# A change to a kernel

A Trainium2 kernel in raw Bass. Each change is traced through the code before it is run; then its result is given, and at the end why.

## The inputs

The reference program's inputs, by name, type and shape:

~~~text
x: float32 [64, 64, 128]
ctx_1024: float32 [64, 64, 128]
mask_BxS2_bk0: bool [64, 64]
L0_attn_params: float32 [16, 36]
L0_attn_Wv: float32 [128, 128]
L0_attn_bv: float32 [128]
L0_attn_Wo: float32 [128, 128]
L0_attn_bo: float32 [128]
L0_xattn_W_Q: float32 [128, 1024]
L0_xattn_W_K: float32 [128, 1024]
L0_xattn_W_V: float32 [128, 1024]
L0_xattn_W_O: float32 [1024, 128]
L0_ffn_Wqkv: float32 [6, 128, 3072]
L0_ffn_q_scale: float32 [6, 64]
L0_ffn_k_scale: float32 [6, 64]
L0_ffn_Wo: float32 [6, 1024, 128]
L0_ffn_ln_g: float32 [6, 128]
L0_ffn_ln_b: float32 [6, 128]
L0_ffn_W1: float32 [6, 128, 682]
L0_ffn_b1: float32 [6, 682]
L0_ffn_W2: float32 [6, 341, 128]
L0_ffn_b2: float32 [6, 128]
~~~

## The kernel

This version passes the check below. Parts that the changes do not touch are left out, as marked.

~~~python
import numpy as np
from contextlib import ExitStack
import concourse.bass as bass
from concourse import mybir
FP32, BF16, I32, U8 = mybir.dt.float32, mybir.dt.bfloat16, mybir.dt.int32, mybir.dt.uint8
ALU = mybir.AluOpType
ACT = mybir.ActivationFunctionType
AX = mybir.AxisListType
BATCH, SEQ, DIM = 64, 64, 128
TILES = BATCH * SEQ // 128
HEADS, PAIRS = 16, 8
HD = 64
# ... lines 13 to 16 left out
FF_CHUNKS = [(c * 128, min(128, FF - c * 128)) for c in range(3)]
# ... lines 18 to 22 left out
def at_least(eng, sem, value):
    if not isinstance(value, int) or value > 0:
        eng.wait_ge(sem, value)
# ... lines 26 to 41 left out
def capped(value, most):
    return min(value, most) if isinstance(value, int) else value
def flat(ap):
    return ap.rearrange("p a b -> p (a b)")
def build(nc, x, ctx_in, mask, params, wvT, bv, woT_a, bo, wq, wk, wv, wo_x, wqkv, q_scale, k_scale, wo,
          ln_gT, ln_bT, w1, b1T, w2, b2, c_ident, c_shift, c_causal, c_rot, c_heads8, out):
    es = ExitStack()
    with es:
# ... lines 50 to 67 left out
        m.identb = sb("identb", [128, 128], BF16)
        m.causalb = sb("causalb", [128, 512], BF16)
# ... lines 70 to 119 left out
        m.bank = [es.enter_context(nc.psum_tensor(f"bank{n}", [128, 512], FP32)) for n in range(8)]
# ... lines 121 to 135 left out
def setup(nc, sem, m):
    dma, dmac = sem("setup_dma"), sem("setup_tril_zero")
    cast, zeroed, made = sem("setup_cast"), sem("setup_zeroed"), sem("setup_made")
# ... lines 139 to 148 left out
    for side in range(2):
        for c, (at, rows) in enumerate(FF_CHUNKS):
            loads.append((m.b1col[0:rows, side, c, :], m.b1T[side * FF + at:side * FF + at + rows, :]))
    half = HD // 2
    for n, s in enumerate((m.q_scale, m.k_scale)):
        wide = s.rearrange("l (a d) -> a l d", a=1)
        loads.append((m.scales[:, n, 0, :, :], wide.to_broadcast([128, DEPTH, HD])))
        for to, frm in ((0, half), (half, 0)):
            loads.append((m.scales[:, n, 1, :, to:to + half],
                          wide[:, :, frm:frm + half].to_broadcast([128, DEPTH, half])))
    with nc.Block() as block:
# ... lines 160 to 191 left out
        def _(dve):
            dve.wait_ge(dma, 16 * len(loads))
            dve.tensor_copy(m.identb[:, :], m.ident[:, :]).then_inc(cast, 1)
            dve.tensor_copy(m.causalb[:, :], m.causal).then_inc(cast, 1)
            dve.tensor_scalar(m.maskb[:, :], m.mask8[:, :].bitcast(U8), MASKED, None, ALU.mult).then_inc(cast, 1)
            for n in range(2):
                for frm in range(2):
                    for s, to in ((0, frm), (1, 1 - frm)):
                        at = slice(to * half, (to + 1) * half)
                        dve.tensor_tensor(m.tables[:, :, n, frm, s, :], m.scales[:, n, s, :, at],
                                          m.rot[:, n, s, at].unsqueeze(1).to_broadcast([128, DEPTH, half]), ALU.mult)
            dve.wait_ge(tril_done, 16 * SD)
            dve.tensor_tensor(m.trilbd[:, :].rearrange("p (h j) -> p h j", j=SD),
                              m.tril[:, :].unsqueeze(1).to_broadcast([128, HEADS, SD]),
                              m.heads8[:, :].unsqueeze(2).to_broadcast([128, HEADS, SD]), ALU.mult).then_inc(made, 1)
# ... lines 207 to 220 left out
        def _(pe):
            pe.wait_ge(made, 1)
            pe.transpose(m.bank[0][:, 0:128], m.trilbd[:, :], m.ident[:, :]).then_inc(tril_copied, 1)
            pe.wait_ge(made, 2)
            pe.matmul(m.bank[1][:, 0:128], m.trilT[:, :], m.trilT[:, :], start=True, stop=True).then_inc(tril_copied, 1)
        @block.scalar
        def _(act):
            act.wait_ge(tril_copied, 1)
            act.activation(m.trilT[:, :], m.bank[0][:, 0:128], ACT.Copy).then_inc(made, 1)
            act.wait_ge(tril_copied, 2)
            act.activation(m.wqk[:, :], m.bank[1][:, 0:128], ACT.Copy).then_inc(made, 1)
def finish(nc, sem, m):
# ... lines 233 to 236 left out
    with nc.Block() as block:
        @block.vector
        def _(dve):
            for c in range(parts):
                part = slice(c * n, (c + 1) * n)
                dve.tensor_tensor(m.X[:, part, :], m.X[:, part, :], m.Y[:, part, :], ALU.add).then_inc(summed, 1)
        @block.sync
        def _(sp):
            for c in range(parts):
                part = slice(c * n, (c + 1) * n)
# ... lines 247 to 258 left out
def load_second_ff(sp, m, l, par):
    at, rows = FF_CHUNKS[2]
    sp.dma_start(m.W2[:, par, 0:2 * DIM].rearrange("p (c n) -> p c n", n=DIM),
                 m.w2[l, 0:at, :].rearrange("(c p) n -> p c n", p=128)).then_inc(m.w_2, 16)
    sp.dma_start(m.W2[0:rows, par, 2 * DIM:3 * DIM], m.w2[l, at:FF, :]).then_inc(m.w_2, 16)
    sp.dma_start(m.W2[rows:rows + 1, par, 2 * DIM:3 * DIM], m.b2[l:l + 1, :]).then_inc(m.w_2, 16)
def self_attention(nc, sem, m):
    N = TILES
# ... lines 267 to 271 left out
    s.qk = sem("self_qk")
# ... lines 273 to 305 left out
    with nc.Block() as block:
# ... lines 307 to 319 left out
        def _(pe):
            mm = nc.tensor.matmul
            def out_projection(t):
                pe.wait_ge(s.ot_copied, t + 1)
                mm(b[4][:, 0:128], OT[:, 0:128], m.woT_sb[:, :], start=True, stop=False)
                mm(b[4][:, 0:128], m.ones[:, :], m.borow[:, :], start=False, stop=True).then_inc(s.wo, 1)
            def queries_keys(t, par):
                pe.wait_ge(s.pre_copied, t + 1)
                at_least(pe, s.qT, 2 * t)
                mm(b[0][:, 0:128], m.wqk[:, :], xsT[par], start=True, stop=True).then_inc(s.qk, 1)
            def values(t, par):
                at_least(pe, s.v_copied, t)
                mm(b[6][:, 0:128], xsT[par], m.wvT_sb[:, :], start=True, stop=False)
                mm(b[6][:, 0:128], m.ones[:, :], m.bvrow[:, :], start=False, stop=True).then_inc(s.v, 1)
            def scores(t, par):
# ... lines 335 to 337 left out
                for j in range(2):
                    for n in range(8):
                        hp, bb = 4 * j + n // 2, n % 2
                        last = mm(b[4 + j][:, n * 64:(n + 1) * 64], flat(qTbd[:, hp, bb, :, :]),
                                  kT[:, bb * 64:bb * 64 + 64], start=True, stop=True)
# ... lines 343 to 350 left out
            def head_outputs(i, par):
                t = i - 2
                pe.wait_ge(s.v_copied, capped(i, N))
                pe.wait_ge(s.pt_copied, 4 * (t + 1))
                for h in range(HEADS):
                    probs = flat(m.PTbd[:, h, :, :])
                    last = mm(b[6][:, 0:128], V[par][:, h * DIM:(h + 1) * DIM], probs,
# ... lines 358 to 389 left out
        def _(act):
# ... lines 391 to 398 left out
            def probs_out(t, j):
                act.wait_ge(s.pt, 2 * t + j + 1)
                for bb in range(2):
                    rows = slice(64 * bb, 64 * bb + 64)
                    copy(m.PTbd[rows, 8 * j:8 * j + 8, bb, :],
# ... lines 404 to 430 left out
        def _(dve):
# ... lines 432 to 441 left out
            def row_sums(i, j):
                heads = slice(8 * j, 8 * j + 8)
# ... lines 444 to 462 left out
            def turn(i, par, pre, head, mid, tail):
# ... lines 464 to 466 left out
                if head:
                    dve.wait_ge(s.qk, i + 1)
                    at_least(dve, s.scores, 2 * i)
                    for bb in range(2):
                        tt(qTbd[:, :, bb, :, :],
                           b[0][:, bb * 64:(bb + 1) * 64].unsqueeze(1).unsqueeze(1).to_broadcast([128, PAIRS, 2, SEQ]),
# ... lines 473 to 510 left out
def cross_attention(nc, sem, m):
    N = TILES
    b = m.bank
    S_BANK, QT_BANK, KT_BANK = (b[0], b[3]), (b[1], b[2]), (b[0], b[3])
    V_BANK, PT_BANK, PV_BANK = (b[5], b[1]), (b[6], b[7]), (b[2], b[4])
# ... lines 516 to 522 left out
    s.q, s.q_copied, s.k, s.k_copied = pair("q"), pair("q_copied"), pair("k"), pair("k_copied")
# ... lines 524 to 532 left out
    with nc.Block() as block:
# ... lines 534 to 540 left out
        def _(pe):
            mm = nc.tensor.matmul
# ... lines 543 to 550 left out
            def out_projection(t):
                if exists(t):
                    pe.wait_ge(s.o_copied[0], t + 1)
                    pe.wait_ge(s.o_copied[1], t + 1)
                    for c in range(PAIRS):
                        at = (c % 2) * 512 + c // 2 * 128
                        last = mm(OUT[:, 0:128], m.OT[:, t % 2, at:at + 128], WO[:, c * 128:(c + 1) * 128],
                                  start=(c == 0), stop=(c == PAIRS - 1))
                    last.then_inc(s.wo, 1)
            def queries(t, j):
                if exists(t):
# ... lines 562 to 566 left out
                    for n in range(4):
                        at = j * 512 + n * 128
                        last = mm(QT_BANK[j][:, n * 128:(n + 1) * 128], WQ[:, at:at + 128], m.xsT[:, t % 2, :],
                                  start=True, stop=True)
                    last.then_inc(s.q[j], 1)
            def keys(t, j):
                if exists(t):
                    at_least(pe, s.less[j], t)
                    for n in range(4):
                        at = j * 512 + n * 128
                        last = mm(KT_BANK[j][:, n * 128:(n + 1) * 128], WK[:, at:at + 128], m.ctxT[:, t % 2, :],
                                  start=True, stop=True)
                    last.then_inc(s.k[j], 1)
            def probs_turned(t, j):
                if exists(t):
# ... lines 582 to 584 left out
                    for n in range(4):
                        at = j * 512 + n * 128
                        last = turned(PT_BANK[j][:, n * 128:(n + 1) * 128], m.P[:, t % 2, at:at + 128])
                    last.then_inc(s.p_turned[j], 1)
            def scores(t):
                if exists(t):
                    for j in range(2):
                        pe.wait_ge(s.q_copied[j], t + 1)
# ... lines 593 to 595 left out
                    crossed = ((0, 0), (1, 1), (0, 1), (1, 0))
                    for a, bb in crossed:
                        half, seq = slice(64 * a, 64 * a + 64), 2 * t + bb
                        row = m.maskb[half, seq * SEQ:(seq + 1) * SEQ]
                        mm(S_BANK[a][64 * bb:64 * bb + 64, :], m.identb[half, half],
                           row.unsqueeze(1).to_broadcast([64, PAIRS, SEQ]), start=True, stop=False)
                    for hp in range(PAIRS):
                        for a, bb in crossed:
                            head, at = slice(64 * a, 64 * a + 64), hp * 128 + bb * 64
                            last = mm(S_BANK[a][64 * bb:64 * bb + 64, hp * 64:(hp + 1) * 64], m.qT[head, t % 2, at:at + 64],
                                      m.kT[head, t % 2, at:at + 64], start=False, stop=hp == PAIRS - 1)
                            if hp == PAIRS - 1 and (a, bb) in ((0, 1), (1, 0)):
                                last.then_inc(s.scores, 1)
            def head_outputs(t):
                if exists(t):
# ... lines 611 to 613 left out
                    for j in range(4):
                        for bb in range(2):
                            for e, a in ((0, 0), (1, 1), (0, 1), (1, 0)):
                                rows, head = slice(64 * e, 64 * e + 64), slice(64 * a, 64 * a + 64)
                                vals, probs = bb * 512 + j * 128 + a * 64, (4 * a + j) * 128 + bb * 64
                                last = mm(PV_BANK[e][head, j * 128 + bb * 64:j * 128 + bb * 64 + 64],
                                          m.V[rows, t % 2, vals:vals + 64], m.PT[rows, t % 2, probs:probs + 64],
                                          start=True, stop=True)
                                if j == 3 and bb == 1 and (e, a) in ((0, 1), (1, 0)):
                                    last.then_inc(s.o, 1)
            def values(t, bb):
                if exists(t):
                    cols = WV.rearrange("p (j e n) -> p e j n", e=2, n=128)
                    for e in range(2):
                        last = mm(V_BANK[bb][64 * e:64 * e + 64, :], m.ctxT[:, t % 2, bb * 64:bb * 64 + 64],
                                  cols[:, e, :, :], start=True, stop=True)
                    last.then_inc(s.v[bb], 1)
# ... lines 631 to 644 left out
        def _(act):
# ... lines 646 to 651 left out
            def queries_out(t, j):
                if exists(t):
                    act.wait_ge(s.q[j], t + 1)
                    copy(m.qT[:, t % 2, j * 512:(j + 1) * 512], QT_BANK[j][:, :]).then_inc(s.q_copied[j], 1)
# ... lines 656 to 659 left out
            def values_out(t, bb):
                if exists(t):
                    act.wait_ge(s.v[bb], t + 1)
                    copy(m.V[:, t % 2, bb * 512:(bb + 1) * 512], V_BANK[bb][:, :]).then_inc(s.v_copied[bb], 1)
# ... lines 664 to 697 left out
        def _(dve):
# ... lines 699 to 701 left out
            def less_maximum(t, a):
                if exists(t):
                    mx = m.mx[:, 8 * a:8 * a + 8]
                    dve.wait_ge(s.scores, 2 * t + 2)
                    nc.vector.tensor_reduce(mx, by_head(S_BANK[a][:, :]), AX.X, ALU.max).then_inc(s.mx[a], 1)
                    dve.wait_ge(s.mx[a], t + 1)
                    tt(by_head(m.P[:, t % 2, a * 512:(a + 1) * 512]), by_head(S_BANK[a][:, :]),
# ... lines 709 to 734 left out
        def _(pool):
# ... lines 736 to 742 left out
            def inverse_deviation(t):
                if exists(t):
                    one = slice(t % 2, t % 2 + 1)
# ... lines 746 to 757 left out
QUERIES, KEYS = 0, 1
# ... lines 759 to 762 left out
def inside(t, n):
    return not isinstance(t, int) or 0 <= t < n
def filling(t, n):
    return isinstance(t, int) and t < n
def draining(t, n):
    return isinstance(t, int) and t >= n
def local(nc, sem, m):
    N = TILES * DEPTH
    b = m.bank
    QK_BANK = {(QUERIES, 0): 1, (KEYS, 1): 0, (QUERIES, 1): 4, (KEYS, 0): 3}
    TURNED_IN, TURNED_OUT = b[3], b[6]
    KT_BANK, QT_BANK, V_BANK = (b[2], b[1]), (b[4], b[7]), (b[6], b[5])
    S_BANK, PT_BANK, PV_BANK = (b[2], b[1]), (b[5], b[7]), (b[5], b[2])
# ... lines 776 to 780 left out
    s.qk, s.squared, s.rotated = sem("local_qk"), sem("local_squared"), sem("local_rotated")
# ... lines 782 to 784 left out
    s.q_turned, s.q_copied = sem("local_q_turned"), sem("local_q_copied")
    s.v, s.v_copied = sem("local_v"), sem("local_v_copied")
    s.scores, s.mx, s.less = sem("local_scores"), sem("local_mx"), sem("local_less")
    s.scaled, s.probs, s.row_sum = sem("local_scaled"), sem("local_probs"), sem("local_row_sum")
    s.inverse, s.normal = sem("local_inverse"), sem("local_normal")
    s.p_turned, s.p_copied = sem("local_p_turned"), sem("local_p_copied")
    s.o, s.o_copied, s.wo, s.y1 = sem("local_o"), sem("local_o_copied"), sem("local_wo"), sem("local_y1")
    s.stats, s.var, s.vare, s.pow, s.rstd = (sem("local_stats"), sem("local_var"), sem("local_vare"), sem("local_pow"),
                                             sem("local_rstd"))
    s.xn, s.xn_turned, s.xn_copied = sem("local_xn"), sem("local_xn_turned"), sem("local_xn_copied")
    s.ff, s.gelu, s.h, s.w2, s.y = sem("local_ff"), sem("local_gelu"), sem("local_h"), sem("local_w2"), sem("local_y")
    held = sem("local_held")
    def tile_of(buf, t):
        return flat(buf[:, bass.ds(t % TILES, 1), :])
    def layer(t):
        return t // TILES
    with nc.Block() as block:
        @block.sync
        def _(sp):
            def shifted(dst, ready, k, t):
                one = bass.ds(t % TILES, 1)
                sp.dma_start(dst[:, k, 0:64], flat(m.Y[:, one, 0:64])).then_inc(ready, 16)
                sp.dma_start(dst[1:64, k, 64:128], flat(m.Y[0:63, one, 64:128])).then_inc(ready, 16)
                sp.dma_start(dst[65:128, k, 64:128], flat(m.Y[64:127, one, 64:128])).then_inc(ready, 16)
            def layer_input(t, k, l):
                if inside(t, N):
                    at_least(sp, s.x_turned, t - 1)
                    hold(sp, held)
                    if isinstance(t, int) or l > 0:
                        at_least(sp, s.y, t - TILES + 1)
                    hold(sp, held)
                    shifted(m.ystat, s.ystat[k % 2], k % 2, t)
            def ff_input(t, k):
                if inside(t, N):
                    sp.wait_ge(s.y1, t + 1)
                    hold(sp, held)
                    at_least(sp, s.xn, t - 1)
                    hold(sp, held)
                    shifted(m.ys, s.ys[k % 2], k % 2, t)
            def turn(i, k, l):
                layer_input(i + 1, k + 1, l)
                ff_input(i - 5, k - 5)
            layer_input(0, 0, 0)
            for l in range(DEPTH):
                first = l * TILES
                for n in range(10):
                    turn(first + n, n, l)
                    if n == 5 and l > 0:
                        sp.wait_ge(s.ff, 3 * first)
                        load_first_ff(sp, m, l)
                    if l + 1 < DEPTH:
                        if 2 <= n < 6:
                            at_least(sp, s.v, 2 * first)
                            load_input_weights(sp, m, l + 1, (l + 1) % 2, n - 2)
                        if n == 8:
                            at_least(sp, s.wo, first)
                            load_output_weights(sp, m, l + 1, (l + 1) % 2)
                        if n == 9:
                            at_least(sp, s.w2, first)
                            load_second_ff(sp, m, l + 1, (l + 1) % 2)
                for n in range(10, TILES):
                    turn(first + n, n, l)
                if l + 1 < DEPTH:
                    sp.wait_ge(s.v, 2 * (first + TILES))
                    load_value_weights(sp, m, l + 1)
            for i in range(N, N + 5):
                turn(i, i % 2, DEPTH)
        @block.tensor
        def _(pe):
            mm = nc.tensor.matmul
            def turned(dst, src):
                return nc.tensor.transpose(dst, src, m.ident[:, :])
            def input_turned(t, k):
                if inside(t, N):
                    pe.wait_ge(s.ystat[k % 2], 24 * (t - k % 2) + 48)
# ... lines 860 to 865 stand in the diff
                    pe.wait_ge(s.h, 3 * (t + 1))
                    pe.wait_ge(m.w_2, 48 * layer(t) + 48)
                    w2 = m.W2[:, bass.ds(layer(t) % 2, 1), :]
                    for c, (_, rows) in enumerate(FF_CHUNKS):
                        n = rows + (c == 2)
                        last = mm(FF_OUT[:, 0:128], m.H[0:n, k % 2, c, :],
                                  flat(w2[0:n, :, c * 128:(c + 1) * 128]), start=(c == 0), stop=(c == 2))
                    last.then_inc(s.w2, 1)
            def heads_in(t, k, n, half):
                base = n * INNER
                cols = m.WA[:, bass.ds(layer(t) % 2, 1), base:base + INNER]\
                    .rearrange("p l (h z d) -> p z (l h) d", z=2, d=32)
                mm(b[QK_BANK[n, half]][:, :], m.xsT[:, k % 2, :], cols[:, half, :, :], start=True, stop=True)\
                    .then_inc(s.qk, 1)
            def queries_keys(t, k):
                if inside(t, N):
                    pe.wait_ge(s.x_copied, t + 1)
                    pe.wait_ge(m.w_in, 64 * layer(t) + 64)
# ... lines 884 to 898 stand in the diff
                    pe.wait_ge(s.k_scaled, 2 * t + 1)
                    at_least(pe, s.o_copied, 2 * t - 4)
                    if filling(t, 3):
                        at_least(pe, s.less, 2 * t - 1)
                    for n in range(4):
                        last = turned(KT_BANK[0][:, n * 128:(n + 1) * 128], m.R[:, KEYS, 0, n * 128:(n + 1) * 128])
# ... lines 905 to 910 stand in the diff
                        at = 512 + n * 128
                        last = turned(KT_BANK[1][:, n * 128:(n + 1) * 128], m.R[:, KEYS, 0, at:at + 128])
                    last.then_inc(s.k_turned, 1)
            def values(t, k, bb):
                if inside(t, N):
                    cols = m.WV[:, :].rearrange("p (j e n) -> p e j n", e=2, n=128)
                    if bb == 0:
                        at_least(pe, s.xn_copied, t - 5)
                        if filling(t, 6):
                            at_least(pe, s.v_copied, 2 * t)
                    else:
                        if filling(t, 4):
                            at_least(pe, s.v_copied, 2 * t - 1)
                        pe.wait_ge(m.w_v, 16 * layer(t) + 16)
                    hold(pe, held)
                    for e in range(2):
                        last = mm(V_BANK[bb][64 * e:64 * e + 64, :], m.xsT[:, k % 2, bb * 64:bb * 64 + 64],
                                  cols[:, e, :, :], start=True, stop=True)
                    last.then_inc(s.v, 1)
            def scores(t, k):
# ... lines 931 to 940 stand in the diff
                            if hp == PAIRS - 1 and (a, bb) in ((0, 1), (1, 0)):
                                last.then_inc(s.scores, 1)
            def queries_turned(t, j):
# ... lines 944 to 949 stand in the diff
                            at_least(pe, s.q_copied, 2 * t)
                    for n in range(4):
                        at, col = j * 512 + n * 128, n * 128
                        mm(QT_BANK[j][:, col:col + 128], m.R[:, QUERIES, 0, at:at + 128], m.ident[:, :], is_transpose=True,
                           start=True, stop=False)
                        last = mm(QT_BANK[j][:, col:col + 128], m.R[:, QUERIES, 1, at:at + 128], m.ident[:, :],
                                  is_transpose=True, start=False, stop=True)
                    last.then_inc(s.q_turned, 1)
            def probs_turned(t, k, j):
                if inside(t, N):
                    pe.wait_ge(s.normal, 2 * t + j + 1)
                    if j == 0:
                        pe.wait_ge(s.v_copied, capped(2 * t + 7, 2 * N))
                        if draining(t, N - 3):
                            pe.wait_ge(s.o_copied, 2 * t - 1)
                    else:
                        pe.wait_ge(s.q_copied, capped(2 * t + 8, 2 * N))
                        if draining(t, N - 3):
                            pe.wait_ge(s.p_copied, 2 * t)
                    for n in range(4):
                        at = j * 512 + n * 128
                        last = turned(PT_BANK[j][:, n * 128:(n + 1) * 128], m.P[:, k % 2, at:at + 128])
                    last.then_inc(s.p_turned, 1)
            def ff_in(t, k):
                if inside(t, N):
# ... lines 975 to 980 stand in the diff
                    for c, (at, rows) in enumerate(FF_CHUNKS):
                        for side, off in ((0, FF), (1, 0)):
                            last = mm(FF_BANK[c][0:rows, side * 128:(side + 1) * 128], m.W1[:, off + at:off + at + rows],
                                      m.xnT[:, k % 2, :], start=True, stop=True)
                        last.then_inc(s.ff, 1)
            def head_outputs(t, k):
                if inside(t, N):
                    pe.wait_ge(s.p_copied, 2 * t + 2)
                    pe.wait_ge(s.less, capped(2 * t + 5, 2 * N))
                    if draining(t, N - 2):
                        pe.wait_ge(s.o_copied, 2 * t)
                    hold(pe, held)
                    for j in range(4):
                        for bb in range(2):
                            for e, a in ((0, 0), (1, 1), (0, 1), (1, 0)):
                                keys, head = slice(64 * e, 64 * e + 64), slice(64 * a, 64 * a + 64)
                                vals, probs = bb * 512 + j * 128 + a * 64, (4 * a + j) * 128 + bb * 64
                                last = mm(PV_BANK[e][head, j * 128 + bb * 64:j * 128 + bb * 64 + 64],
                                          m.V[keys, k % 4, vals:vals + 64], m.PT[keys, k % 2, probs:probs + 64],
                                          start=True, stop=True)
                                if j == 3 and bb == 1 and (e, a) in ((0, 1), (1, 0)):
                                    last.then_inc(s.o, 1)
            def out_projection(t, k):
                if inside(t, N):
                    pe.wait_ge(s.o_copied, 2 * t + 2)
                    pe.wait_ge(m.w_out, 16 * layer(t) + 16)
                    pe.wait_ge(s.less, capped(2 * t + 8, 2 * N))
                    if draining(t, N - 3):
                        pe.wait_ge(s.y1, t)
                    wo = m.WO[:, bass.ds(layer(t) % 2, 1), :]
                    for c in range(PAIRS):
                        at = (c % 2) * 512 + c // 2 * 128
                        last = mm(OUT[:, 0:128], m.OT[:, k % 2, at:at + 128], flat(wo[:, :, c * 128:(c + 1) * 128]),
                                  start=(c == 0), stop=(c == PAIRS - 1))
                    last.then_inc(s.wo, 1)
            def normal_turned(t, k):
                if inside(t, N):
                    pe.wait_ge(s.xn, t + 1)
                    pe.wait_ge(s.v_copied, capped(2 * t + 12, 2 * N))
                    if draining(t, N - 5):
                        pe.wait_ge(s.xn_copied, t)
                    turned(TURNED_OUT[:, 0:128], m.xn[:, k % 2, :]).then_inc(s.xn_turned, 1)
            def turn(i, k):
                input_turned(i, k)
                ff_out(i - 7, k - 7)
                queries_keys(i, k)
                keys_turned(i - 1, k - 1)
                values(i, k, 1)
                scores(i - 1, k - 1)
                queries_turned(i, 0)
                queries_turned(i, 1)
                values(i, k, 0)
                probs_turned(i - 3, k - 3, 0)
                probs_turned(i - 3, k - 3, 1)
                ff_in(i - 6, k - 6)
                head_outputs(i - 3, k - 3)
                out_projection(i - 4, k - 4)
                normal_turned(i - 5, k - 5)
            turns(pe, turn, N)
        @block.scalar
        def _(act):
            def copy(dst, src):
                return nc.scalar.activation(dst, src, ACT.Copy)
            def input_out(t, k):
                if inside(t, N):
                    act.wait_ge(s.x_turned, t + 1)
                    copy(m.xsT[:, k % 2, :], TURNED_IN[:, 0:128]).then_inc(s.x_copied, 1)
            def outputs_out(t, k):
                if inside(t, N):
                    act.wait_ge(s.o, 2 * t + 2)
                    for e in range(2):
                        copy(m.OT[:, k % 2, e * 512:(e + 1) * 512], PV_BANK[e][:, :]).then_inc(s.o_copied, 1)
            def normal_out(t, k):
                if inside(t, N):
                    act.wait_ge(s.xn_turned, t + 1)
                    nc.scalar.activation(m.xnT[:, k % 2, :], TURNED_OUT[:, 0:128], ACT.Identity,
                                         scale=m.gcol[:, bass.ds(layer(t), 1)], bias=m.bcol[:, bass.ds(layer(t), 1)])\
                        .then_inc(s.xn_copied, 1)
# ... lines 1059 to 1065 stand in the diff
                                         b[QK_BANK[n, half]][:, :].rearrange("p (h d) -> p h d", d=32), ACT.Square)\
                        .then_inc(s.squared, 1)
            def keys_out(t, k, j):
                if inside(t, N):
                    act.wait_ge(s.k_turned, 2 * t + j + 1)
                    copy(m.kT[:, k % 2, j * 512:(j + 1) * 512], KT_BANK[j][:, :]).then_inc(s.k_copied, 1)
            def exponents(t, k, a):
                if inside(t, N):
                    act.wait_ge(s.scaled, 2 * t + a + 1)
                    part = m.P[:, k % 2, a * 512:(a + 1) * 512]
                    nc.scalar.activation(part, part, ACT.Exp, scale=8.0).then_inc(s.probs, 1)
            def values_out(t, k, bb):
                if inside(t, N):
                    act.wait_ge(s.v, 2 * t + 2 - bb)
                    copy(m.V[:, k % 4, bb * 512:(bb + 1) * 512], V_BANK[bb][:, :]).then_inc(s.v_copied, 1)
            def normalised(t, k):
                if inside(t, N):
                    act.wait_ge(s.rstd, t + 1)
                    nc.scalar.activation(m.xn[:, k % 2, :], m.ys[:, k % 2, :], ACT.Identity,
                                         scale=m.rstd[:, k % 2:k % 2 + 1], bias=m.nmr[:, k % 2:k % 2 + 1]).then_inc(s.xn, 1)
            def queries_out(t, k, j):
                if inside(t, N):
                    act.wait_ge(s.q_turned, 2 * t + j + 1)
                    copy(m.qT[:, k % 2, j * 512:(j + 1) * 512], QT_BANK[j][:, :]).then_inc(s.q_copied, 1)
            def probs_out(t, k, j):
                if inside(t, N):
                    act.wait_ge(s.p_turned, 2 * t + j + 1)
                    copy(m.PT[:, k % 2, j * 512:(j + 1) * 512], PT_BANK[j][:, :]).then_inc(s.p_copied, 1)
            def gates(t, k):
                if inside(t, N):
                    for c, (_, rows) in enumerate(FF_CHUNKS):
                        act.wait_ge(s.ff, 3 * t + c + 1)
                        nc.scalar.activation(m.G[0:rows, k % 2, c, :], FF_BANK[c][0:rows, 0:128], ACT.Gelu,
                                             bias=m.b1col[0:rows, 1, c, bass.ds(layer(t), 1)]).then_inc(s.gelu, 1)
                    nc.scalar.activation(m.spare[:, :], m.minus_half[:, :], ACT.Exp)
            def turn(i, k):
                input_out(i, k)
# ... lines 1103 to 1110 stand in the diff
                exponents(i - 2, k - 2, 0)
                exponents(i - 2, k - 2, 1)
                values_out(i, k, 1)
                normalised(i - 5, k - 5)
                queries_out(i, k, 0)
                queries_out(i, k, 1)
                values_out(i, k, 0)
                probs_out(i - 3, k - 3, 0)
                probs_out(i - 3, k - 3, 1)
                gates(i - 6, k - 6)
            turns(act, turn, N)
        @block.vector
        def _(dve):
            tt = nc.vector.tensor_tensor
            def attention_added(t, k):
                if inside(t, N):
                    dve.wait_ge(s.wo, t + 1)
                    y = tile_of(m.Y, t)
                    tt(y, y, OUT[:, 0:128], ALU.add).then_inc(s.y1, 1)
            def ff_added(t, k):
                if inside(t, N):
# ... lines 1132 to 1140 stand in the diff
                    both = bass.AP(dst.tensor, dst.offset, [dst.ap[0], [1056 if half == 0 else 992, 2], [64, 16], [1, 32]])
                    src = b[QK_BANK[n, half]][:, :].rearrange("p (h d) -> p h d", d=32)
                    tab = m.tables[:, bass.ds(layer(t), 1), n, half, :, :].rearrange("p l w d -> p (l w) d")
                    tt(both, src.unsqueeze(1).to_broadcast([128, 2, 16, 32]), tab.unsqueeze(2).to_broadcast([128, 2, 16, 32]),
                       ALU.mult).then_inc(s.rotated, 1)
            def statistics(t, k):
                if inside(t, N):
                    dve.wait_ge(s.ys[k % 2], 24 * (t - k % 2) + 48)
                    hold(dve, held)
                    nc.vector.bn_stats(m.stats[:, :], m.ys[:, k % 2, :]).then_inc(s.stats, 1)
                    dve.wait_ge(s.stats, t + 1)
                    hold(dve, held)
# ... lines 1153 to 1159 stand in the diff
            def seeded(t, k):
                if inside(t, N):
                    ssm, bits = m.ssm[:, k % 2, :], m.bits[:, k % 2, :]
                    dve.wait_ge(s.summed, 2 * t + 2)
                    nc.vector.tensor_scalar(ssm, m.ss[:, k % 2, :], 1e-24, None, ALU.max).then_inc(s.seed, 1)
                    dve.wait_ge(s.seed, 3 * t + 1)
                    nc.vector.tensor_scalar(bits, ssm.bitcast(I32), 1, None, ALU.arith_shift_right).then_inc(s.seed, 1)
                    dve.wait_ge(s.seed, 3 * t + 2)
                    nc.vector.tensor_scalar(m.seed[:, k % 2, :], bits, -1.0, RSQRT_MAGIC, ALU.mult, ALU.add)\
                        .then_inc(s.seed, 1)
            def by_head(ap):
                return ap.rearrange("p (n k) -> p n k", k=SEQ)
            def maximum(t, a):
                if inside(t, N):
                    dve.wait_ge(s.scores, 2 * t + 2)
                    nc.vector.tensor_reduce(m.mx[:, 8 * a:8 * a + 8], by_head(S_BANK[a][:, :]), AX.X, ALU.max)\
                        .then_inc(s.mx, 1)
            def less_maximum(t, k, a):
                if inside(t, N):
                    dve.wait_ge(s.mx, 2 * t + a + 1)
                    at_least(dve, s.p_turned, 2 * t - 3 + a)
                    tt(by_head(m.P[:, k % 2, a * 512:(a + 1) * 512]), by_head(S_BANK[a][:, :]),
                       m.mx[:, 8 * a:8 * a + 8].unsqueeze(2).to_broadcast([128, 8, SEQ]), ALU.subtract).then_inc(s.less, 1)
            def row_sums(t, k, a):
                if inside(t, N):
                    dve.wait_ge(s.probs, 2 * t + a + 1)
                    nc.vector.tensor_reduce(m.row_sum[:, 8 * a:8 * a + 8], by_head(m.P[:, k % 2, a * 512:(a + 1) * 512]),
                                            AX.X, ALU.add).then_inc(s.row_sum, 1)
            def inverse_sums(t, k, a):
                if inside(t, N):
                    dve.wait_ge(s.row_sum, 2 * t + a + 1)
                    nc.vector.reciprocal(m.inv_sum[:, k % 2, 8 * a:8 * a + 8], m.row_sum[:, 8 * a:8 * a + 8])\
                        .then_inc(s.inverse, 1)
            def gated(t, k):
                if inside(t, N):
                    for c, (_, rows) in enumerate(FF_CHUNKS):
                        dve.wait_ge(s.gelu, 3 * t + c + 1)
                        nc.vector.scalar_tensor_tensor(
                            out=m.H[0:rows, k % 2, c, :], in0=FF_BANK[c][0:rows, 128:256],
                            scalar=m.b1col[0:rows, 0, c, bass.ds(layer(t), 1)],
                            in1=m.G[0:rows, k % 2, c, :], op0=ALU.add, op1=ALU.mult).then_inc(s.h, 1)
            def turn(i, k):
# ... lines 1202 to 1211 stand in the diff
                maximum(i - 1, 0)
                maximum(i - 1, 1)
                less_maximum(i - 1, k - 1, 0)
                less_maximum(i - 1, k - 1, 1)
                row_sums(i - 2, k - 2, 0)
                row_sums(i - 2, k - 2, 1)
                inverse_sums(i - 2, k - 2, 0)
                inverse_sums(i - 2, k - 2, 1)
                gated(i - 6, k - 6)
            turns(dve, turn, N)
        @block.gpsimd
        def _(pool):
            tt = nc.gpsimd.tensor_tensor
            def wide(small):
                return small.unsqueeze(2).to_broadcast([128, 8, HD])
            def by_head(ap):
                return ap.rearrange("p (n k) -> p n k", k=HD)
            def keys_added(t, j):
                if inside(t, N):
                    if j == 0:
                        pool.wait_ge(s.rotated, 4 * t + 4)
                    at = slice(j * 512, (j + 1) * 512)
                    tt(m.R[:, KEYS, 0, at], m.R[:, KEYS, 0, at], m.R[:, KEYS, 1, at], ALU.add).then_inc(s.k_added, 1)
            def keys_scaled(t, k, j):
                if inside(t, N):
                    pool.wait_ge(s.k_added, 2 * t + j + 1)
                    if j == 0:
                        pool.wait_ge(s.lengths, 12 * t + 12)
                    part = by_head(m.R[:, KEYS, 0, j * 512:(j + 1) * 512])
                    tt(part, part, wide(m.rn[:, k % 4, 16 + 8 * j:24 + 8 * j]), ALU.mult).then_inc(s.k_scaled, 1)
            def scores_scaled(t, k, a):
                if inside(t, N):
                    pool.wait_ge(s.less, 2 * t + a + 1)
                    part = by_head(m.P[:, k % 2, a * 512:(a + 1) * 512])
                    tt(part, part, wide(m.rn[:, k % 4, a:16:2]), ALU.mult).then_inc(s.scaled, 1)
            def probs_scaled(t, k, a):
                if inside(t, N):
                    pool.wait_ge(s.inverse, 2 * t + a + 1)
                    part = by_head(m.P[:, k % 2, a * 512:(a + 1) * 512])
                    tt(part, part, wide(m.inv_sum[:, k % 2, 8 * a:8 * a + 8]), ALU.mult).then_inc(s.normal, 1)
            def inverse_deviation(t, k):
                if inside(t, N):
                    one = slice(k % 2, k % 2 + 1)
                    pool.wait_ge(s.var, t + 1)
                    hold(pool, held)
                    nc.gpsimd.tensor_scalar(m.vare[:, :], m.mv[:, k % 2, 1:2], EPS, None, ALU.add).then_inc(s.vare, 1)
                    pool.wait_ge(s.vare, t + 1)
                    tt(m.rstd[:, one], m.vare[:, :], m.minus_half[:, :], ALU.pow).then_inc(s.pow, 1)
                    pool.wait_ge(s.pow, t + 1)
                    hold(pool, held)
                    nc.gpsimd.tensor_scalar(m.nmr[:, one], m.mv[:, k % 2, 0:1], m.rstd[:, one], -1.0, ALU.mult, ALU.mult)\
                        .then_inc(s.rstd, 1)
            def inverse_lengths(t, k):
                if inside(t, N):
                    pool.wait_ge(s.seed, 3 * t + 3)
                    y = m.seed[:, k % 2, :].bitcast(FP32)
                    for step in range(3):
                        done = 12 * t + 4 * step
                        if step:
                            pool.wait_ge(s.lengths, done)
                        tt(m.rn_a[:, :], y, y, ALU.mult).then_inc(s.lengths, 1)
                        pool.wait_ge(s.lengths, done + 1)
                        tt(m.rn_b[:, :], m.rn_a[:, :], m.ssm[:, k % 2, :], ALU.mult).then_inc(s.lengths, 1)
                        pool.wait_ge(s.lengths, done + 2)
                        hold(pool, held)
                        nc.gpsimd.tensor_scalar(m.rn_a[:, :], m.rn_b[:, :], -0.5, 1.5, ALU.mult, ALU.add)\
                            .then_inc(s.lengths, 1)
                        pool.wait_ge(s.lengths, done + 3)
                        tt(m.rn[:, k % 4, :], y, m.rn_a[:, :], ALU.mult).then_inc(s.lengths, 1)
                        y = m.rn[:, k % 4, :]
            def turn(i, k):
                keys_scaled(i - 1, k - 1, 0)
# ... lines 1284 to 1293 left out
def constants():
# ... lines 1295 to 1301 left out
    half = np.arange(0, HD, 2, dtype=f32)
    inv_freq = (1.0 / np.power(f32(10000.0), half / f32(HD))).astype(f32)
    pos = np.arange(SEQ, dtype=f32)
    freqs = np.tile(pos[:, None] * inv_freq[None, :], (1, 2)).astype(f32)
    base = ((half + f32(0.4 * HD)) / f32(1.4 * HD)).astype(f32)
# ... lines 1307 to 1336 left out
~~~

## The check

Each version is built for the chip and then run in the instruction-level simulator with its race detector on. The run must end, and the outputs must be finite and agree with the reference within bounds. A version can fail by a data race, a semaphore race, a deadlock, NaN or inf, wrong values, a read of memory that it has not written, or a refusal by the build. The simulator fills memory that was never written with NaN and refuses most reads of bytes that still belong to an earlier tile.

## Change 1, to the kernel above

~~~diff
--- before.py
+++ after.py
@@ -860,6 +860,7 @@
                     at_least(pe, s.h, 3 * (t - 6))
                     if filling(t, 7):
                         at_least(pe, s.rotated, 4 * t)
+                        at_least(pe, s.squared, 4 * t)
                     turned(TURNED_IN[:, 0:128], m.ystat[:, k % 2, :]).then_inc(s.x_turned, 1)
             def ff_out(t, k):
                 if inside(t, N):
@@ -884,15 +885,17 @@
                     at_least(pe, s.y1, t - 4)
                     if filling(t, 5):
                         at_least(pe, s.rotated, 4 * t - 3)
+                        at_least(pe, s.squared, 4 * t - 3)
                         at_least(pe, s.less, 2 * t - 2)
                     heads_in(t, k, QUERIES, 0)
+                    if filling(t, 7):
+                        at_least(pe, s.q_copied, 2 * t - 1)
+                    heads_in(t, k, QUERIES, 1)
                     at_least(pe, s.y, t - 6)
                     if filling(t, 7):
                         at_least(pe, s.rotated, 4 * t)
+                        at_least(pe, s.squared, 4 * t)
                     heads_in(t, k, KEYS, 1)
-                    if filling(t, 7):
-                        at_least(pe, s.q_copied, 2 * t - 1)
-                    heads_in(t, k, QUERIES, 1)
                     heads_in(t, k, KEYS, 0)
             def keys_turned(t, k):
                 if inside(t, N):
@@ -905,6 +908,7 @@
                     last.then_inc(s.k_turned, 1)
                     pe.wait_ge(s.k_scaled, 2 * t + 2)
                     pe.wait_ge(s.rotated, capped(4 * t + 5, 4 * N))
+                    pe.wait_ge(s.squared, capped(4 * t + 5, 4 * N))
                     if draining(t, N - 1):
                         pe.wait_ge(s.y1, t - 3)
                     for n in range(4):
@@ -931,10 +935,13 @@
                 if inside(t, N):
                     pe.wait_ge(s.q_copied, 2 * t + 2)
                     pe.wait_ge(s.k_copied, 2 * t + 2)
-                    for a in range(2):
-                        mm(S_BANK[a][:, :], m.identb[:, :], m.causalb[:, :], start=True, stop=False)
+                    crossed = ((0, 0), (1, 1), (0, 1), (1, 0))
+                    for a, bb in crossed:
+                        half = slice(64 * a, 64 * a + 64)
+                        mm(S_BANK[a][64 * bb:64 * bb + 64, :], m.identb[half, half], m.causalb[half, :],
+                           start=True, stop=False)
                     for hp in range(PAIRS):
-                        for a, bb in ((0, 0), (1, 1), (0, 1), (1, 0)):
+                        for a, bb in crossed:
                             head, at = slice(64 * a, 64 * a + 64), hp * 128 + bb * 64
                             last = mm(S_BANK[a][64 * bb:64 * bb + 64, hp * 64:(hp + 1) * 64], m.qT[head, k % 2, at:at + 64],
                                       m.kT[head, k % 2, at:at + 64], start=False, stop=hp == PAIRS - 1)
@@ -944,6 +951,7 @@
                 if inside(t, N):
                     if j == 0:
                         pe.wait_ge(s.rotated, 4 * t + 2)
+                        pe.wait_ge(s.squared, 4 * t + 2)
                     else:
                         at_least(pe, s.p_copied, 2 * t - 6)
                         if filling(t, 4):
@@ -975,6 +983,7 @@
                     pe.wait_ge(s.xn_copied, t + 1)
                     pe.wait_ge(m.w_1, 16 * layer(t) + 16)
                     pe.wait_ge(s.rotated, capped(4 * t + 28, 4 * N))
+                    pe.wait_ge(s.squared, capped(4 * t + 28, 4 * N))
                     if draining(t, N - 6):
                         pe.wait_ge(s.y, t)
                         pe.wait_ge(s.h, 3 * t)
@@ -1059,7 +1068,7 @@
             def squares(t, n, half, at):
                 if inside(t, N):
                     act.wait_ge(s.qk, 4 * t + at + 1)
-                    if at < 2:
+                    if at % 2 == 0:
                         at_least(act, s.summed, 2 * t - 1 + n)
                     by_half = m.sq[:, n, :].rearrange("p (h z d) -> p z h d", z=2, d=32)
                     nc.scalar.activation(by_half[:, half, :, :],
@@ -1103,8 +1112,8 @@
                 outputs_out(i - 4, k - 4)
                 normal_out(i - 6, k - 6)
                 squares(i, QUERIES, 0, 0)
-                squares(i, KEYS, 1, 1)
-                squares(i, QUERIES, 1, 2)
+                squares(i, QUERIES, 1, 1)
+                squares(i, KEYS, 1, 2)
                 squares(i, KEYS, 0, 3)
                 keys_out(i - 1, k - 1, 0)
                 keys_out(i - 1, k - 1, 1)
@@ -1132,9 +1141,9 @@
                     dve.wait_ge(s.w2, t + 1)
                     y = tile_of(m.Y, t)
                     tt(y, y, FF_OUT[:, 0:128], ALU.add).then_inc(s.y, 1)
-            def rotary(t, n, half, squared):
-                if inside(t, N):
-                    dve.wait_ge(s.squared, 4 * t + squared)
+            def rotary(t, n, half, made):
+                if inside(t, N):
+                    dve.wait_ge(s.qk, 4 * t + made)
                     if n == KEYS and half == 0:
                         at_least(dve, s.k_turned, 2 * t)
                     dst = m.R[:, n, 0, half * 32:half * 32 + 32]
@@ -1153,7 +1162,7 @@
                     nc.vector.bn_aggr(m.mv[:, k % 2, :], m.stats[:, :]).then_inc(s.var, 1)
             def squares_summed(t, k, n):
                 if inside(t, N):
-                    dve.wait_ge(s.squared, 4 * t + 3 + n)
+                    dve.wait_ge(s.squared, 4 * t + 2 + 2 * n)
                     nc.vector.tensor_reduce(m.ss[:, k % 2, 16 * n:16 * n + 16],
                                             m.sq[:, n, :].rearrange("p (h d) -> p h d", d=HD), AX.X, ALU.add)\
                         .then_inc(s.summed, 1)
@@ -1202,10 +1211,10 @@
                 attention_added(i - 5, k - 5)
                 ff_added(i - 7, k - 7)
                 rotary(i, QUERIES, 0, 1)
+                rotary(i, QUERIES, 1, 2)
+                squares_summed(i, k, QUERIES)
                 statistics(i - 5, k - 5)
-                squares_summed(i, k, QUERIES)
                 squares_summed(i, k, KEYS)
-                rotary(i, QUERIES, 1, 3)
                 seeded(i, k)
                 rotary(i, KEYS, 0, 4)
                 rotary(i, KEYS, 1, 4)
~~~

### Trace

1. The hunks, in order.
   - `input_turned`: adds a PE wait on `s.squared >= 4t` while filling (bank 3).
   - `queries_keys`: PE order becomes Q0 (bank 1), Q1 (bank 4), K1 (bank 0), K0 (bank 3), with added `s.squared` waits.
   - `keys_turned`, `queries_turned`, `ff_in`: each gains an `s.squared` wait beside its `s.rotated` wait.
   - `scores`: the 128-row mask matmul becomes four 64x64-tile matmuls per pass over `crossed`, into banks 2 and 1, reading `identb` and `causalb` by halves.
   - `squares`: the `s.summed` guard moves from `at < 2` to `at % 2 == 0`; the ACT order becomes Q0, Q1, K1, K0.
   - `rotary`: waits on `s.qk` instead of `s.squared`.
   - `squares_summed`: threshold becomes `4t + 2 + 2n`. The DVE order becomes Q0, Q1, sum Q, statistics, sum K, then K0 and K1.

2. Counts of `s.qk`. PE increments once per `heads_in`. For t=0: Q0 gives 1, Q1 2, K1 3, K0 4. ACT waits `4 * t + at + 1` with at 0, 1, 2, 3 in that order, so each square waits for its own bank. DVE waits `4 * t + made` with 1, 2, 4, 4, which covers Q0, Q1, K0 and K1. For t=10 the values are 41 to 44. These agree.

3. Counts of `s.squared` and `s.summed`. The sum over queries waits 4t+2, which is now Q0 and Q1. The sum over keys waits 4t+4. Before overwriting `m.sq` queries, ACT waits `2 * t - 1 + n` with n=0, that is 2t-1, the query sum of t-1. For keys at=2 and n=1 give 2t, the key sum of t-1. The second half of each pair follows on the same queue. This closes.

4. Can PE overwrite a bank that ACT still reads?
   - Bank 4: `queries_turned` waits rotated 4t+2 and squared 4t+2, both halves of queries in the new order.
   - Bank 1: `keys_turned` waits 4t+5 on both, the Q0 of tile t+1.
   - Banks 0 and 3 while filling: 4t on both.
   - `ff_in` waits 4t+28, all four of tile t+6. The line that defines `FF_BANK` is left out, but no bank's square is missing from this count.
   - The last trip is capped at 4N, which both semaphores reach.

5. Does the moved `q_copied >= 2t-1` wait make a cycle? It needs `queries_out(t-1, 0)` in ACT's previous turn, which needs `queries_turned(t-1, 0)` in PE's previous turn. For t=1 it waits for 1, which comes from tile 0. `at_least(pe, s.y, t - 6)` now stands between Q1 and K1. It needs `ff_added(t-7)`, which precedes `rotary(t)` on DVE and needs `ff_out(t-7)`, earlier in PE's turn. DVE's query sum needs only Q0 and Q1. No cycle appears.

6. Does `rotary` lose protection for `m.R`? The query half of `m.R` is read by PE's transposes of t-1. They stand ahead of `heads_in(t)`, and the Trainium skill's TensorE page says matmuls complete in program order, so `s.qk >= 4t+1` implies those reads are over. The key half keeps `at_least(dve, s.k_turned, 2 * t)`. Closed.

7. The mask in `scores`. Formerly rows 64bb of bank a took `causalb` rows 64bb; now they take rows 64a. Are the two halves equal? Each half is one 64-position sequence, so a causal mask should repeat. The lines that fill it are left out, so this stays unproved but likely. `identb[half, half]` is a 64x64 identity. Each mask matmul opens its own two quadrants of its bank over all 512 columns, and the later `start=False` matmuls hit exactly those. In `scores`, bank a is fed only from row half a, so there two row tiles never share a bank.

8. The first mask matmul now follows a wait directly, while other tiled first matmuls (`values`, `head_outputs`) have `hold(pe, held)` in front. What `hold` does is left out. Whether the new tiled matmul needs one cannot be decided from the printed lines.

9. What else did the old `dve.wait_ge(s.squared, 4 * t + squared)` order? Take t=0. PE finishes Q0 into bank 1 and `s.qk` becomes 1. ACT passes `act.wait_ge(s.qk, 1)` and reads `b[QK_BANK[n, half]][:, :]`, bank 1, all 128 partitions and 512 columns, for the Square. DVE passes `dve.wait_ge(s.qk, 1)` and reads the same `b[QK_BANK[n, half]][:, :]` for the product. No semaphore orders one read against the other.
   The same holds for Q1 in bank 4. For the keys, the sum over keys waits 4t+4, so both key squares end before DVE reads banks 3 and 0; those two stay ordered.

10. Is a read beside a read harmless? For values in an ordinary memory it would be. The Trainium skill's PSUM page says otherwise for this one: any two different engines on the same bank and quadrant at once raise `PSUM_COLLISION`, ScalarE-read with VectorE-read included, and the hardware does not arbitrate. Colliding readers mostly get wrong data. Before the change, `rotary(i, QUERIES, 0, 1)` waited for squared 4t+1 and Q1 for 4t+3, so these reads were apart. The added PE waits protect against overwriting, not against this pair.

11. The rest. PE's waits on `s.squared` add a second waiter to a monotone semaphore with one incrementing engine, so no semaphore race appears. `seeded` and `less_maximum` keep their own waits.

12. Weighing. Counts, bank reuse and the cycle check close; the mask halves and `hold` rest on left-out lines. The fault that the printed lines show is the unordered pair of ACT `squares` and DVE `rotary` on banks 1 and 4, released by one `s.qk` value and met on tile 0. The forecast is a PSUM bank conflict there. The remaining doubt is whether the check counts two reads of a bank as a conflict; if it does not, the rest points to a pass.

Verdict before the run: it fails with a data race (chance of passing: 42 in 100).

### Result

The version failed with a data race.

~~~text
PsumBankConflict: PSUM bank conflict (core 0): Activation READ(bank1) and the earlier DVE READ(bank1) both use PSUM bank 1, partitions 0-31, and nothing orders them: the earlier instruction is DVE instruction #909 and engine Activation is only synchronized with DVE instructions through #908.
Prior Instruction I-51006 : DVE TensorTensor wait:S[local_qk]>=1 out=[dt.float32@R_set:[[4096, 128], [1056, 2], [64, 16], [1, 32]]] in=[dt.float32@bank1_set:[[512, 128], [0, 2], [1, 512]], dt.float32@tables_set:[[1536, 128], [32, 2], [0, 16], [1, 32]]] op=AluOpType.mult  update:S[local_rotated]++1
Current Instruction I-42176 : ACT Activation wait:S[local_qk]>=1 out=[dt.float32@sq_set:[[2048, 128], [64, 16], [1, 32]]] in=[dt.float32@bank1_set:[[512, 128], [1, 512]], 0, 1, 0] func=ActivationFunctionType.Square  update:S[local_squared]++1
~~~

## Trying a fix

Step 9: DVE #909 is `rotary` and I-42176 is `squares`, both released by `local_qk` >= 1 on bank 1; bank 4 has the same gap at 2. Rotary must again follow the square. With `made` 1, 2, 4, 4, a wait on `s.squared` supplies this in the new order.

~~~diff
--- before.py
+++ after.py
@@ -1144,5 +1144,5 @@
             def rotary(t, n, half, made):
                 if inside(t, N):
-                    dve.wait_ge(s.qk, 4 * t + made)
+                    dve.wait_ge(s.squared, 4 * t + made)
                     if n == KEYS and half == 0:
                         at_least(dve, s.k_turned, 2 * t)
~~~

ACT squares Q0, Q1, K1, K0, so counts 4t+1, 4t+2 and 4t+4 cover every bank that `rotary` reads, and each implies its matmul. No cycle appears: the query squares and the key squares need only DVE work that stands earlier. PE's added waits become redundant. The remaining risk is a hidden fault in the tiled mask matmuls, whose equal halves and missing `hold` rest on left-out lines; both seem likely harmless. Chance of passing: 84 in 100.

The patched version passed the check.

The run confirms that the restored wait closes the conflict, on bank 4 as well as bank 1; the patched version was not run on a chip. The patch cures the fault. It gives up the early start of `rotary` on the query banks and leaves PE's added `s.squared` waits redundant. For the two query squares the order could also be set in `squares`, by a wait on `s.rotated` (not run); for the key squares such a wait would deadlock, since DVE's sum over the keys waits for them and stands ahead of the key `rotary` calls. As the forecast admits, its words on the mask halves and `hold` guess at left-out lines.

## Why change 1 failed

The deciding rule comes from the Trainium skill's PSUM page: two different engines may not access one bank and quadrant at once, two reads included. Before the change, `dve.wait_ge(s.squared, 4 * t + squared)` kept DVE's read behind ACT's. On a chip, the page reports `PSUM_COLLISION` for such reads and mostly wrong data where they overlap. The failing version was not run on one.

The trace in hindsight. The forecast was right. Steps 9 and 10 decided it, and both hold. The recounts agree: `s.qk` 41 to 44 at t=10, the old thresholds 4t+1 and 4t+3, and 4t+28 as all four products of tile t+6.

The result settles step 12's doubt: the check counts two reads as a conflict. The split mask and the new order of `heads_in` remain in the patched version, so the doubts of steps 7 and 8 did not fail the simulator. Both rested on left-out lines, as did step 4's claim about `FF_BANK`. No second fault showed.

To carry over. When a change lets two engines read the same quadrant of a PSUM bank on the producer's semaphore instead of one after the other, check that a wait still orders those reads; waits that protect the bank from its next writer do not.
